# Earlier preparation of attention stack slot 1, and later, split initialisation of the DRAM scratch tensors

A Trainium2 kernel in raw Bass, reviewed for correctness before it was run.

## The reference

~~~python
import numpy as np
import jax
import jax.numpy as jnp
def _softmax(x, axis=-1):
    return jax.nn.softmax(x, axis=axis)
def _gelu(x):
    return jax.nn.gelu(x, approximate=True)
def _silu(x):
    return jax.nn.silu(x)
def _sigmoid(x):
    return jax.nn.sigmoid(x)
def _layernorm(x, axis=-1, eps=1e-05):
    m = jnp.mean(x, axis=axis, keepdims=True)
    v = jnp.var(x, axis=axis, keepdims=True)
    return (x - m) / jnp.sqrt(v + eps)
def _scatter_add(tgt, idx, src, axis=0):
    return tgt.at[idx].add(src)
def _segment_sum(src, seg, n):
    return jax.ops.segment_sum(src, seg, n)
kernel_name = 'mk_hybrid_d1_jaxref_r8_86414c'
def setup_inputs(seed: int=0):
    np.random.seed(seed)
    _w = jnp.asarray
    def _L0_attn_a_setup():
        import jax, jax.numpy as jnp
        import numpy as np
        D_MODEL = 256
        NUM_HEADS = 16
        HEAD_DIM = D_MODEL // NUM_HEADS
        SCALE = HEAD_DIM ** (-0.5)
        ALPHA = 1.0
        key = jax.random.key(seed)
        ks = jax.random.split(key, 9)
        B, T = (2, 256)
        s = 0.02
        w = lambda k: jax.random.normal(k, (D_MODEL, D_MODEL), jnp.float32) * s
        b = lambda k: jax.random.normal(k, (D_MODEL,), jnp.float32) * s
        return {'x': jax.random.normal(ks[0], (B, T, D_MODEL), jnp.float32), 'q_w': w(ks[1]), 'q_b': b(ks[2]), 'k_w': w(ks[3]), 'k_b': b(ks[4]), 'v_w': w(ks[5]), 'v_b': b(ks[6]), 'o_w': w(ks[7]), 'o_b': b(ks[8])}
    _L0_attn_a_in = _L0_attn_a_setup()
    def _L0_attn_b_setup():
        import jax, jax.numpy as jnp
        import numpy as np
        D_MODEL = 256
        HEADS = 16
        HEAD_DIM = D_MODEL // HEADS
        key = jax.random.key(seed)
        ks = jax.random.split(key, 9)
        s = 1.0 / np.sqrt(D_MODEL)
        return {'input_sequences': jax.random.normal(ks[0], (4, 256, D_MODEL), jnp.float32), 'Wq': jax.random.normal(ks[1], (D_MODEL, D_MODEL), jnp.float32) * s, 'bq': jax.random.normal(ks[2], (D_MODEL,), jnp.float32) * 0.01, 'Wk': jax.random.normal(ks[3], (D_MODEL, D_MODEL), jnp.float32) * s, 'bk': jax.random.normal(ks[4], (D_MODEL,), jnp.float32) * 0.01, 'Wv': jax.random.normal(ks[5], (D_MODEL, D_MODEL), jnp.float32) * s, 'bv': jax.random.normal(ks[6], (D_MODEL,), jnp.float32) * 0.01, 'Wo': jax.random.normal(ks[7], (D_MODEL, D_MODEL), jnp.float32) * s, 'bo': jax.random.normal(ks[8], (D_MODEL,), jnp.float32) * 0.01}
    _L0_attn_b_in = _L0_attn_b_setup()
    def _L0_ffn_setup():
        import jax, jax.numpy as jnp
        import numpy as np
        D_MODEL = 256
        D_HIDDEN = 176
        NUM_SHARED = 2
        NUM_ROUTED = 32
        TOP_K = 6
        def _expert_apply(xf, w1, b1, w2, b2):
            return jnp.maximum(xf @ w1 + b1, 0.0) @ w2 + b2
        key = jax.random.key(seed)
        ks = jax.random.split(key, 11)
        d, h = (D_MODEL, D_HIDDEN)
        s1 = 1.0 / np.sqrt(d)
        s2 = 1.0 / np.sqrt(h)
        x = jax.random.normal(ks[0], (2, 256, d), dtype=jnp.float32)
        sw1 = jax.random.uniform(ks[1], (NUM_SHARED, d, h), jnp.float32, -s1, s1)
        sb1 = jax.random.uniform(ks[2], (NUM_SHARED, h), jnp.float32, -s1, s1)
        sw2 = jax.random.uniform(ks[3], (NUM_SHARED, h, d), jnp.float32, -s2, s2)
        sb2 = jax.random.uniform(ks[4], (NUM_SHARED, d), jnp.float32, -s2, s2)
        rw1 = jax.random.uniform(ks[5], (NUM_ROUTED, d, h), jnp.float32, -s1, s1)
        rb1 = jax.random.uniform(ks[6], (NUM_ROUTED, h), jnp.float32, -s1, s1)
        rw2 = jax.random.uniform(ks[7], (NUM_ROUTED, h, d), jnp.float32, -s2, s2)
        rb2 = jax.random.uniform(ks[8], (NUM_ROUTED, d), jnp.float32, -s2, s2)
        router_w = jax.random.uniform(ks[9], (d, NUM_ROUTED), jnp.float32, -s1, s1)
        router_b = jax.random.uniform(ks[10], (NUM_ROUTED,), jnp.float32, -s1, s1)
        return {'x': x, 'sw1': sw1, 'sb1': sb1, 'sw2': sw2, 'sb2': sb2, 'rw1': rw1, 'rb1': rb1, 'rw2': rw2, 'rb2': rb2, 'router_w': router_w, 'router_b': router_b}
    _L0_ffn_in = _L0_ffn_setup()
    _d = {'L0_attn_a_x': _L0_attn_a_in['x'], 'L0_attn_a_q_w': _L0_attn_a_in['q_w'], 'L0_attn_a_q_b': _L0_attn_a_in['q_b'], 'L0_attn_a_k_w': _L0_attn_a_in['k_w'], 'L0_attn_a_k_b': _L0_attn_a_in['k_b'], 'L0_attn_a_v_w': _L0_attn_a_in['v_w'], 'L0_attn_a_v_b': _L0_attn_a_in['v_b'], 'L0_attn_a_o_w': _L0_attn_a_in['o_w'], 'L0_attn_a_o_b': _L0_attn_a_in['o_b'], 'L0_attn_b_Wq': _L0_attn_b_in['Wq'], 'L0_attn_b_bq': _L0_attn_b_in['bq'], 'L0_attn_b_Wk': _L0_attn_b_in['Wk'], 'L0_attn_b_bk': _L0_attn_b_in['bk'], 'L0_attn_b_Wv': _L0_attn_b_in['Wv'], 'L0_attn_b_bv': _L0_attn_b_in['bv'], 'L0_attn_b_Wo': _L0_attn_b_in['Wo'], 'L0_attn_b_bo': _L0_attn_b_in['bo'], 'L0_ffn_sw1': _L0_ffn_in['sw1'], 'L0_ffn_sb1': _L0_ffn_in['sb1'], 'L0_ffn_sw2': _L0_ffn_in['sw2'], 'L0_ffn_sb2': _L0_ffn_in['sb2'], 'L0_ffn_rw1': _L0_ffn_in['rw1'], 'L0_ffn_rb1': _L0_ffn_in['rb1'], 'L0_ffn_rw2': _L0_ffn_in['rw2'], 'L0_ffn_rb2': _L0_ffn_in['rb2'], 'L0_ffn_router_w': _L0_ffn_in['router_w'], 'L0_ffn_router_b': _L0_ffn_in['router_b']}
    _x0 = _d['L0_attn_a_x']
    _d['L0_attn_a_x'] = jax.random.normal(jax.random.fold_in(jax.random.key(seed), 1), (4, 1024, 256), dtype=_x0.dtype)
    del _x0
    return _d
def reference(L0_attn_a_x, L0_attn_a_q_w, L0_attn_a_q_b, L0_attn_a_k_w, L0_attn_a_k_b, L0_attn_a_v_w, L0_attn_a_v_b, L0_attn_a_o_w, L0_attn_a_o_b, L0_attn_b_Wq, L0_attn_b_bq, L0_attn_b_Wk, L0_attn_b_bk, L0_attn_b_Wv, L0_attn_b_bv, L0_attn_b_Wo, L0_attn_b_bo, L0_ffn_sw1, L0_ffn_sb1, L0_ffn_sw2, L0_ffn_sb2, L0_ffn_rw1, L0_ffn_rb1, L0_ffn_rw2, L0_ffn_rb2, L0_ffn_router_w, L0_ffn_router_b):
    def _L0_attn_a_ref(x, q_w, q_b, k_w, k_b, v_w, v_b, o_w, o_b):
        import jax, jax.numpy as jnp
        import numpy as np
        D_MODEL = 256
        NUM_HEADS = 16
        HEAD_DIM = D_MODEL // NUM_HEADS
        SCALE = HEAD_DIM ** (-0.5)
        ALPHA = 1.0
        B, T, D = x.shape
        H, HD = (NUM_HEADS, HEAD_DIM)
        def proj_split(w, bias):
            y = x @ w.T + bias
            return y.reshape(B, T, H, HD).transpose(0, 2, 1, 3).reshape(B * H, T, HD)
        Q = proj_split(q_w, q_b)
        K = proj_split(k_w, k_b)
        V = proj_split(v_w, v_b)
        S = jnp.einsum('hid,hjd->hij', K, Q) * SCALE
        idx = jnp.arange(T)
        delta = idx[:, None] - idx[None, :]
        decay = jnp.where(delta < 0, 0.0, -delta.astype(jnp.float32) ** ALPHA)
        S = jnp.where(delta < 0, -jnp.inf, S) + decay
        C = jax.nn.softmax(S, axis=-1)
        attn = jnp.einsum('hij,hjd->hid', C, V)
        attn = attn.reshape(B, H, T, HD).transpose(0, 2, 1, 3).reshape(B, T, D)
        return attn @ o_w.T + o_b
    def _L0_attn_b_ref(input_sequences, Wq, bq, Wk, bk, Wv, bv, Wo, bo):
        import jax, jax.numpy as jnp
        import numpy as np
        D_MODEL = 256
        HEADS = 16
        HEAD_DIM = D_MODEL // HEADS
        B, S, D = input_sequences.shape
        q = input_sequences @ Wq + bq
        k = input_sequences @ Wk + bk
        v = input_sequences @ Wv + bv
        q = q.reshape(B, S, HEADS, HEAD_DIM).transpose(0, 2, 1, 3)
        k = k.reshape(B, S, HEADS, HEAD_DIM).transpose(0, 2, 1, 3)
        v = v.reshape(B, S, HEADS, HEAD_DIM).transpose(0, 2, 1, 3)
        scores = jnp.einsum('bhqd,bhkd->bhqk', q, k) / np.sqrt(HEAD_DIM).astype(np.float32)
        causal = jnp.tril(jnp.ones((S, S), dtype=bool))
        scores = jnp.where(causal, scores, -jnp.inf)
        weights = jax.nn.softmax(scores, axis=-1)
        ctx = jnp.einsum('bhqk,bhkd->bhqd', weights, v)
        ctx = ctx.transpose(0, 2, 1, 3).reshape(B, S, D)
        return ctx @ Wo + bo
    def _L0_ffn_ref(x, sw1, sb1, sw2, sb2, rw1, rb1, rw2, rb2, router_w, router_b):
        import jax, jax.numpy as jnp
        import numpy as np
        D_MODEL = 256
        D_HIDDEN = 176
        NUM_SHARED = 2
        NUM_ROUTED = 32
        TOP_K = 6
        def _expert_apply(xf, w1, b1, w2, b2):
            return jnp.maximum(xf @ w1 + b1, 0.0) @ w2 + b2
        B, S, d = x.shape
        flat = x.reshape(-1, d)
        T = flat.shape[0]
        def sh_body(acc, p):
            w1, b1, w2, b2 = p
            return (acc + _expert_apply(flat, w1, b1, w2, b2), None)
        shared_out, _ = jax.lax.scan(sh_body, jnp.zeros_like(flat), (sw1, sb1, sw2, sb2))
        shared_out = shared_out / NUM_SHARED
        logits = flat @ router_w + router_b
        probs = jax.nn.softmax(logits, axis=-1)
        topk_p, topk_i = jax.lax.top_k(probs, TOP_K)
        topk_p = topk_p / jnp.sum(topk_p, axis=-1, keepdims=True)
        gates = jnp.zeros((T, NUM_ROUTED), dtype=flat.dtype)
        gates = gates.at[jnp.arange(T)[:, None], topk_i].add(topk_p)
        def r_body(acc, p):
            w1, b1, w2, b2, g = p
            return (acc + g[:, None] * _expert_apply(flat, w1, b1, w2, b2), None)
        routed_out, _ = jax.lax.scan(r_body, jnp.zeros_like(flat), (rw1, rb1, rw2, rb2, gates.T))
        return (shared_out + routed_out).reshape(B, S, d)
    x = L0_attn_a_x
    x = x + _L0_attn_a_ref(_layernorm(x, axis=-1), L0_attn_a_q_w, L0_attn_a_q_b, L0_attn_a_k_w, L0_attn_a_k_b, L0_attn_a_v_w, L0_attn_a_v_b, L0_attn_a_o_w, L0_attn_a_o_b)
    x = x + _L0_ffn_ref(_layernorm(x, axis=-1), L0_ffn_sw1, L0_ffn_sb1, L0_ffn_sw2, L0_ffn_sb2, L0_ffn_rw1, L0_ffn_rb1, L0_ffn_rw2, L0_ffn_rb2, L0_ffn_router_w, L0_ffn_router_b)
    x = x + _L0_attn_b_ref(_layernorm(x, axis=-1), L0_attn_b_Wq, L0_attn_b_bq, L0_attn_b_Wk, L0_attn_b_bk, L0_attn_b_Wv, L0_attn_b_bv, L0_attn_b_Wo, L0_attn_b_bo)
    x = x + _L0_ffn_ref(_layernorm(x, axis=-1), L0_ffn_sw1, L0_ffn_sb1, L0_ffn_sw2, L0_ffn_sb2, L0_ffn_rw1, L0_ffn_rb1, L0_ffn_rw2, L0_ffn_rb2, L0_ffn_router_w, L0_ffn_router_b)
    return x
_drawn_inputs = setup_inputs
def setup_inputs(seed=0):
    import zlib
    import numpy as np
    out = dict(_drawn_inputs(seed))
    spreads = {}
    factors = {'L0_attn_a_q_w': 6.829,
     'L0_attn_a_q_b': 64.0,
     'L0_attn_a_k_w': 6.67,
     'L0_attn_a_k_b': 32.486,
     'L0_attn_a_v_b': 4.581,
     'L0_attn_b_bq': 40.595,
     'L0_attn_b_bk': 64.0,
     'L0_attn_b_bv': 4.886,
     'L0_attn_b_bo': 5.038,
     'L0_ffn_rb1': 4.636}
    for name, (base, spread) in spreads.items():
        noise = np.random.default_rng([zlib.crc32(name.encode()), seed]).standard_normal(out[name].shape)
        drawn = base * np.exp(spread * noise) if base else spread * noise
        out[name] = jnp.asarray(drawn.astype(out[name].dtype))
    for name, factor in factors.items():
        out[name] = (out[name] * factor).astype(out[name].dtype)
    return out
~~~

## The kernel before

This version passed the check below.

Parts that the change does not touch are left out, as marked.

~~~python
from contextlib import ExitStack
import numpy as np
import concourse.bass as bass
from concourse import mybir
F32 = mybir.dt.float32
F32R = mybir.dt.float32r
BF16 = mybir.dt.bfloat16
U32 = mybir.dt.uint32
ALU = mybir.AluOpType
ACT = mybir.ActivationFunctionType
AX = mybir.AxisListType
ds = bass.ds
P = 128
B, T, D = 4, 1024, 256
H, HD = 16, 16
NL = 2
NTOK = B * T
NT = NTOK // P
BLK = 512
NBLK = NTOK // BLK
TPB = BLK // P
KD = D // P
EPS = 1e-5
NEG = -(2.0 ** 100)
NE, NSH, TOPK, HID = 32, 2, 6, 176
NCS = 3
HIDS = NCS * P
HC = HID // 2
HB = 97
TT, TJ = 384, 3
NTILE = 96
RW = 320
ID = D + NE
TRASH = TT
REG0 = TRASH + TOPK * P
STRIDE = NTOK + TT
NROWS = REG0 + NE * STRIDE
ROUTE = (("base", NE), ("trash", 8), ("ids", NT))
TABLE = (("lincl", NE * NE), ("thr", 11), ("tau", 1), ("tau_rows", 1))
W1, W2 = KD * HID, 2 * D
W2ROWS = 112
EARLY = 10
UPB = T // BLK
HG = 4
NU = B * H // HG
NQB = T // P
SROWS = 68
NPHASE = 4
ENGINES = 5
# ... lines 50 to 88 left out
MAX_JOBS = max_jobs()
SLOTS = exp_slots()
NJ, NS = len(MAX_JOBS), len(SLOTS)
MAX_SLOTS = 8
OUT0_AT = NJ * 7 // MAX_SLOTS
LAYER_TASKS = out_task(NU - 1, 1) + 1 + 16
JOB_BANKS = (4, 5, 7)
CHAIN = 205
XB = KD * 2 * BLK
def task_bank(n):
    return JOB_BANKS[n % 3]
PRODUCTS = ((0, 0), (0, 1), (1, 0))
Q_SCALE = HD ** -0.5
def build(nc, a, out):
    qks = nc.dram_tensor("qks_scratch", (2, 2, NU, 64, T), F32, kind="Internal").ap()
    vds = nc.dram_tensor("v_scratch", (NU, P, NQB, HG * 32), F32, kind="Internal").ap()
    xd = nc.dram_tensor("x_scratch", (NTOK, D), F32, kind="Internal").ap()
    xtd = nc.dram_tensor("xT_scratch", (NBLK, P, XB), F32, kind="Internal").ap()
    rows = nc.dram_tensor("expert_rows", (NROWS, RW), F32, kind="Internal").ap()
    acc = [nc.dram_tensor(f"expert_sum{i}", (NTOK + TT, D), F32, kind="Internal").ap() for i in range(2)]
    wsd = nc.dram_tensor("shared_weights_scratch", (P, NCS * 512), F32, kind="Internal").ap()
    tabd = nc.dram_tensor("tile_table_scratch", (P, 2), U32, kind="Internal").ap()
    w2d = nc.dram_tensor("w2_scratch", (NE, W2ROWS, W2), F32, kind="Internal").ap()
    rows_scratch = nc.dram_tensor("rows_scratch", (NL, 2, SROWS - 48, T), F32, kind="Internal").ap()
    ctx = ExitStack()
    with ctx:
        def sb(name, shape, dt):
            return ctx.enter_context(nc.sbuf_tensor(name, shape, dt))
        def sem(name):
            return ctx.enter_context(nc.semaphore(name))
# ... lines 119 to 160 left out
        pexp = work[:, 8192:12288].rearrange("p (r h t) -> p r h t", r=4, h=2)
        xn = work[:, 8192:10240].rearrange("p (r t d) -> p r t d", r=2, t=TPB)
        fqk = work[:, 0:2048].rearrange("p (r f t) -> p r f t", r=2, f=2)
        vst = work[:, 2048:6144].rearrange("p (r t h c) -> p r t h c", r=2, t=TPB, h=H)
        vf = work[:, 6144:8192].rearrange("p (r f t) -> p r f t", r=2, f=2)
        mask32 = work[:, 0:4 * P].rearrange("p (m k) -> p m k", m=4)
# ... lines 167 to 170 left out
        tmp = x[:, 0:1024]
        rowb = [x[:, 4096:6656].rearrange("p (r t w) -> p r t w", r=2, t=TPB)] * (B - 1) + [
            work[:, 3584:6144].rearrange("p (r t w) -> p r t w", r=2, t=TPB)]
        ysum = work[:, 6144:8192].rearrange("p (r t) -> p r t", r=2)
        hbuf = work[:, 8192:9728].rearrange("p (r t) -> p r t", r=3)
        ysb = work[:, 9728:10752].rearrange("p (f t) -> p f t", f=KD)
        raw = split[:, 12288:13824].bitcast(F32).rearrange("p (r n) -> p r n", r=3)
        w1raw = work[:, 0:NE * W1]
        osb = sb("osb", [P, BLK], F32)
        sv = osb[:, 0:320].rearrange("p (s t) -> p s t", s=10)
        summ = split[:, 8192:16384].bitcast(F32).rearrange("p (q n) -> p q n", q=4)
# ... lines 182 to 207 left out
        ps = ctx.enter_context(nc.psum_tensor("ps", [P, 8, BLK], F32))
# ... lines 209 to 215 left out
        s_wload, s_wsplit = sem("qkv_weights_loaded"), sem("qkv_weights_split")
        s_pj, s_pf = sem("proj_ready"), sem("proj_evacuated")
        s_ph, s_pl, s_pd = sem("qk_hi_done"), sem("qk_lo_done"), [sem(f"qk_stored{r}") for r in range(2)]
        s_vt, s_vs, s_vd = sem("v_transposed"), sem("v_staged"), [sem(f"v_stored{r}") for r in range(2)]
        s_rows = [sem(f"constant_rows_loaded{r}") for r in range(3)]
        s_zero = [sem(f"stack_zeroed{r}") for r in range(3)]
        s_zq = sem("first_query_stack_zeroed")
        s_vl = [sem(f"values_loaded{r}") for r in range(3)]
# ... lines 224 to 237 left out
        s_h, s_r, s_hg, s_hi, s_lo = (sem("hidden_ready"), sem("relu_done"),
                                      sem("gated_done"), sem("hidden_hi_done"), sem("hidden_lo_done"))
        s_init, s_b1h = sem("scratch_initialised"), sem("shared_bias_halved")
        s_pos = sem("row_indices_ready")
        s_tab, s_tst, s_tld = sem("tile_table_ready"), sem("tile_table_stored"), sem("tile_table_loaded")
# ... lines 243 to 262 left out
        def x_part(blk, k, s):
            return xT[:, ds(blk * XB + (k * 2 + s) * BLK, BLK)]
        def x_parts(blk, s):
            return xT[:, ds(blk * XB, XB)].rearrange("p (k s t) -> p k s t", k=KD, s=2)[:, :, s, :]
        def apart(e):
            e.sem_inc(s_apart, 1)
        def phase_end(e, L, n):
            apart(e)
            e.drain().then_inc(s_phase, 1)
            e.wait_ge(s_phase, (L * NPHASE + n + 1) * ENGINES)
            apart(e)
        @block.sync
        def _(sp):
            xv = x[:, :].rearrange("p (t d) -> p t d", d=D)
            xin = a["x"].rearrange("b (t p) d -> p (b t) d", p=P)
            def load_input(q):
                sp.dma_start(xv[:, 8 * q:8 * q + 8, :], xin[:, 8 * q:8 * q + 8, :]).then_inc(s_x[q], 16)
            def load_sums(q):
                sp.dma_start(xv[:, 8 * q:8 * q + 8, :], acc[0][q * T:(q + 1) * T]
                             .rearrange("(t p) d -> p t d", p=P)).then_inc(s_cl[q], 16)
                sp.dma_start(summ[:, q].rearrange("p (t d) -> p t d", d=D),
                             acc[1][q * T:(q + 1) * T].rearrange("(t p) d -> p t d", p=P)).then_inc(s_cl[q], 16)
            load_input(0)
            sp.dma_start(ident[:, :], a["ident"]).then_inc(s_const, 16)
            sp.dma_start(mask32, a["masks"].rearrange("m p k -> p m k")).then_inc(s_const, 16)
            sp.dma_start(rwraw, a["rw"].rearrange("(k p) e -> p k e", p=P)).then_inc(s_const, 16)
            for L in range(NL):
                for m in range(3):
                    sp.dma_start(wraw[:, m], a["wqkv"][L, m].rearrange("(k p) n -> p k n", p=P)).then_inc(s_wload, 16)
                sp.dma_start(bqkv, a["bqkv"][L]).then_inc(s_wload, 16)
                sp.dma_start(bo, a["bo"][L:L + 1].partition_broadcast(P).rearrange("p o d -> p (o d)")).then_inc(s_bo, 16)
                for q in range(1, 4):
                    if L:
                        load_sums(q)
                    else:
                        load_input(q)
                if L == 0:
                    sp.dma_start(rows_scratch, a["rows"]).then_inc(s_rowc, 16)
                    sp.dma_start(w2d, a["w2r"]).then_inc(s_init, 16)
                    sp.dma_start(wsd, a["wsh"]).then_inc(s_init, 16)
                    sp.dma_start(rows[0:TT], a["pads"]).then_inc(s_init, 16)
                    for i in range(2):
                        sp.dma_start(acc[i][NTOK:NTOK + TT].rearrange("(j p) d -> p j d", p=P),
                                     a["zeros"].unsqueeze(1).broadcast_to([P, TJ, D])).then_inc(s_init, 16)
                def store_batch(b):
                    for r in range(2):
                        n = L * NBLK + b * 2 + r
                        sp.wait_ge(s_pl, n * 4 + 4 + 4)
                        apart(sp)
                        for m in range(2):
                            for s in range(2):
                                sp.dma_start(
                                    qks[m, s, ds(b * HG, HG), :, r * BLK:(r + 1) * BLK]
                                    .rearrange("(f e) w t -> (e w) f t", f=2),
                                    qkst[:, r, m, s].bitcast(F32)).then_inc(s_pd[r], 16)
                        sp.wait_ge(s_vs, n + 1 + 1)
                        for u in range(HG):
                            sp.dma_start(
                                vds[b * HG + u, :, r * TPB:(r + 1) * TPB, :],
                                vst[:, r, :, HG * u:HG * u + HG, :].rearrange("p t h c -> p t (h c)")
                            ).then_inc(s_vd[r], 16)
                def load_rows(r):
                    sp.wait_ge(s_zero[r], (L + 1) * (1 if r == 0 else 2))
                    if r == 0:
                        sp.wait_ge(s_zq, L + 1)
                    for o in range(2):
                        sp.dma_start(stack32[48:SROWS, r, o], rows_scratch[L, o].unsqueeze(1)
                                     .broadcast_to([SROWS - 48, HG, T])).then_inc(s_rows[r], 16)
                def load_stack(u, r):
                    for o in range(2):
                        for g, s in enumerate(((0, 0, 1), (0, 1, 0))[o]):
                            sp.dma_start(stack32[16 * g:16 * g + 16, r, o],
                                         qks[o, s, u].rearrange("(h w) t -> w h t", h=HG)).then_inc(s_stk[r], 16)
                    sp.wait_ge(s_rows[r], (L + 1) * 32)
                    sp.dma_start(stack32[66:68, r, 0], rows_scratch[L, 0, 0:2].unsqueeze(1)
                                 .broadcast_to([2, HG, T])).then_inc(s_stk[r], 16)
                def load_values(u, r):
                    sp.dma_start(vreg[:, r], vds[u].rearrange("p t (h c) -> p t h c", h=HG)).then_inc(s_vl[r], 16)
                def load_unit(u, r):
                    sp.wait_ge(s_pv, (L * NU + u - 2) * NS + 2)
                    load_stack(u, r)
                    load_values(u, r)
                with sp.Fori(0, B - 1) as b:
                    store_batch(b)
                sp.wait_ge(s_rowc, 16)
                load_rows(0)
                for r in range(2):
                    sp.wait_ge(s_pd[r], (L * B + 1) * 64 + 64)
                load_stack(0, 0)
                store_batch(B - 1)
                phase_end(sp, L, 0)
                for r in range(2):
                    sp.wait_ge(s_pd[r], (L * B + B) * 64 + 64)
                    sp.wait_ge(s_vd[r], (L * B + B) * 64 + 64)
                TASKS = L * LAYER_TASKS
                def load_neg_max(u):
                    sp.wait_ge(s_mr, TASKS + max_task(u) + 1 + 3)
                    for s in range(2):
                        sp.dma_start(stack32[66 + s:67 + s, u % 3, 0].rearrange("p h t -> p (h t)"),
                                     mhl[:, s, :].bitcast(F32)).then_inc(s_mrow, 16)
                def load_x_blocks(b):
                    for r in range(2):
                        at = (b * 2 + r) * BLK
                        sp.dma_start(xb[:, r], xd[at:at + BLK].rearrange("(t p) d -> p t d", p=P)).then_inc(s_xbl, 16)
                def store_x_blocks(b):
                    sp.wait_ge(s_mr, TASKS + route_task(b, 7) + 1 + 3)
                    apart(sp)
                    for r in range(2):
                        at = (b * 2 + r) * BLK
                        sp.dma_start(acc[0][at:at + BLK].rearrange("(t p) d -> p t d", p=P), xb[:, r]).then_inc(s_xps, 16)
                def store_xT(b, r):
                    sp.wait_ge(s_mr, TASKS + route_task(b, 9 + 3 * r) + 1 + 3)
                    apart(sp)
                    sp.dma_start(xtd[b * 2 + r], xr.rearrange("p k s t -> p (k s t)").bitcast(F32)).then_inc(s_xts[r], 16)
                def load_w1(first, last):
                    sp.dma_start(w1raw[:, first * W1:last * W1].rearrange("p (e n) -> p e n", n=W1),
                                 a["w1r"][first:last].rearrange("e p n -> p e n")).then_inc(s_wr1, 16)
                def load_w2(first, last):
                    sp.dma_start(w2raw[:, first * W2:last * W2].rearrange("p (e n) -> p e n", n=W2),
                                 w2d[first:last].rearrange("e p n -> p e n")).then_inc(s_wr2, 16)
                def load_shared_xT(blk):
                    r = blk % 2
                    if blk >= 2:
                        sp.wait_ge(s_h, (L * NBLK + blk - 2) * NCS + NCS)
                        apart(sp)
                    sp.dma_start(xs[:, r].rearrange("p k s t -> p (k s t)").bitcast(F32), xtd[blk]).then_inc(s_xsl[r], 16)
                load_neg_max(0)
                load_values(0, 0)
                for r in (1, 2):
                    load_rows(r)
                    load_stack(r, r)
                    load_values(r, r)
                for u in range(NU):
                    if u < NU - 1:
                        load_neg_max(u + 1)
                    if u < NU - 3:
                        load_unit(u + 3, u % 3)
                    if u == 0:
                        sp.wait_ge(s_init, 80)
                        sp.wait_ge(s_bod, (L + 1) * NT)
                        sp.dma_start(xd.rearrange("(t p) d -> p t d", p=P), xv).then_inc(s_xst, 16)
                    for e in range(2 * u, 2 * u + 2):
                        sp.dma_start(rows[REG0 + e * STRIDE:REG0 + e * STRIDE + TT], a["pads"]).then_inc(s_pad, 16)
                    if u == 2:
                        sp.wait_ge(s_xst, (L + 1) * 16)
                        sp.dma_start(wo.rearrange("p (k n) -> p k n", k=KD),
                                     a["wo"][L].rearrange("(k p) n -> p k n", p=P)).then_inc(s_rtc, 16)
                        sp.dma_start(rb, a["rb"].partition_broadcast(P).rearrange("p o e -> p (o e)")).then_inc(s_rtc, 16)
                        sp.dma_start(route, a["route"]).then_inc(s_rtc, 16)
                    if u % 4 == 0 and u:
                        store_x_blocks(u // 4 - 1)
                    if u % 4 == 1 and u >= 4:
                        store_xT(u // 4 - 1, 0)
                    if u % 4 == 2 and u >= 4:
                        store_xT(u // 4 - 1, 1)
                    if u % 4 == 3:
                        if u > 3:
                            sp.wait_ge(s_xps, (L * NBLK + u // 4 * 2) * 16)
                            sp.wait_ge(s_xnb, L * NBLK + u // 4 * 2)
                            apart(sp)
                        load_x_blocks(u // 4)
                    if u == 12:
                        load_w1(0, EARLY)
                sp.wait_ge(s_pv, (L * NU + NU - 3) * NS + NS + 2)
                apart(sp)
                sp.dma_start(raw.rearrange("p r n -> p (r n)"), wsd).then_inc(s_raw, 16)
                sp.dma_start(b1, a["b1"]).then_inc(s_shared, 16)
                load_w2(16, 24)
                load_w2(27, 32)
                sp.wait_ge(s_pv, (L * NU + NU - 2) * NS + NS + 2)
                for r in range(2):
                    sp.wait_ge(s_xts[r], (L * B + B - 1) * 16)
# ... lines 435 to 441 left out
                def store_shared(blk):
                    r = blk % 2
                    sp.wait_ge(s_ya, (L * NBLK + blk) * 2 + 2 + 1)
                    apart(sp)
                    sp.dma_start(acc[1][blk * BLK:(blk + 1) * BLK].rearrange("(t p) d -> p t d", p=P),
                                 ysum[:, r].rearrange("p (t d) -> p t d", d=D)).then_inc(s_yss[r], 16)
                load_shared_xT(2)
# ... lines 449 to 467 left out
                apart(sp)
                sp.dma_start(tab.rearrange("o (t c) -> o t c", c=2), tabd.unsqueeze(0)).then_inc(s_tld, 16)
                for blk in range(4, NBLK):
                    store_shared(blk)
                load_w2(24, 27)
                for r in range(2):
                    sp.wait_ge(s_disp[r], (L + 1) * (NBLK // 2 * TPB * TOPK * 16))
                    apart(sp)
                load_w1(EARLY, 17)
# ... lines 477 to 484 left out
                def load_tile(i, j):
                    t, r, G = i * 6 + j, j % 3, L * NTILE + i * 6 + j
                    e = sp.value_load(tab[0:1, ds(t * 2, 1)], min_val=0, max_val=NE - 1)
                    at = sp.value_load(tab[0:1, ds(t * 2 + 1, 1)], min_val=0, max_val=NROWS - TT)
                    sp.wait_ge(s_ttp, G + 1)
                    apart(sp)
# ... lines 491 to 493 left out
                    apart(sp)
                    sp.dma_start(xrow[:, r], rows[ds(at, TT), :].rearrange("(p j) w -> p j w", j=TJ)
                                 ).then_inc(s_xr[r], 16)
                    sp.dma_start(b1e[0:HC, r, :], a["b1r"][ds(e, 1)].rearrange("o p c -> p (o c)")
                                 ).then_inc(s_xr[r], 16)
                with sp.Fori(0, NTILE // 6) as i:
# ... lines 500 to 513 left out
        def _(dve):
            v = nc.vector
            dve.sem_inc(s_xl, 2)
            dve.sem_inc(s_vs, 1)
            dve.sem_inc(s_mr, 3)
            dve.sem_inc(s_lo, 3)
# ... lines 520 to 529 left out
            def statistics(tile, tiles):
                for j in range(tiles):
                    last = v.bn_stats(stat[:, ds(tile + j, 1), :].rearrange("p t s -> p (t s)"),
                                      x[:, ds((tile + j) * D, D)])
                return last
            dve.wait_ge(s_const, 48)
# ... lines 536 to 543 left out
            with dve.Fori(0, NL) as L:
# ... lines 545 to 608 left out
                def qkv_block(b, r, ahead):
                    blk = b * 2 + r
                    n = L * NBLK + blk
                    dve.wait_ge(s_pd[r], (L * B + b) * 64 + 64)
                    for m in range(2):
                        for f in range(2):
                            dve.wait_ge(s_pf, n * 6 + m * 2 + f + 1 + 2)
                            v.tensor_copy(qkst[:, r, m, 0, f], fqk[:, m, f]).then_inc(s_ph, 1)
                    if ahead > 2:
                        if r:
                            input_scales(b + 2)
                        normalise_block(blk + 3, 1 - r)
                    if ahead > 1:
                        x_lo(blk + 2, r)
                    dve.wait_ge(s_vd[r], (L * B + b) * 64 + 64)
                    dve.wait_ge(s_vt, n + 1 + 2)
                    for f in range(2):
                        last = v.tensor_copy(vst[:, r, :, 8 * f:8 * f + 8, 0:HD],
                                             ps[:, 6 + f, :].rearrange("p (t h c) -> p t h c", t=TPB, h=8))
                    last.then_inc(s_vs, 1)
                    if r == 0 and b < B - 2:
                        input_var(b + 2)
# ... lines 631 to 633 left out
                for r in range(2):
                    qkv_block(B - 2, r, 3 - r)
                dve.wait_ge(s_pj, (L * NBLK + 4) * 6)
                v.memset(stack32[64:P, 0, 0], 0.0).then_inc(s_zq, 1)
                for r in range(2):
                    qkv_block(B - 1, r, 1 - r)
                TASKS = L * LAYER_TASKS
# ... lines 641 to 648 left out
                def split_max(u):
# ... lines 650 to 659 left out
                    linked()
                    v.tensor_tensor(mhl[:, 1, :], rows, mhl[:, 0, :].bitcast(F32), ALU.subtract).then_inc(s_mr, 1)
                def normalise(u, qt):
                    n = out_task(u, qt)
# ... lines 664 to 669 left out
                    v.tensor_tensor(
                        work[:, at:at + 4 * P].rearrange("p (q c) -> p q c", q=4)[:, :, 0:P // 2]
                        .rearrange("p q (h c) -> p q h c", h=HG),
                        o[:, :, :, 0:HD], rd.unsqueeze(3).broadcast_to([P, 4, HG, HD]), ALU.mult).then_inc(s_mr, 1)
                def merge_batch(b):
                    def transposed(r, k):
# ... lines 676 to 699 left out
                def normalise_rows(b, r):
                    if 0 < b < B - 1:
                        dve.wait_ge(s_disp[r], (L * B + b) * (TPB * TOPK * 16))
                        apart(dve)
                    for j in range(TPB):
# ... lines 705 to 720 left out
                def logits(b, r):
                    n = route_task(b, 10 + 3 * r)
                    dve.wait_ge(s_mj, TASKS + n + 1)
                    v.tensor_tensor(lgt[:, r * TPB:(r + 1) * TPB, :],
                                    ps[:, task_bank(n), 0:TPB * NE].rearrange("p (t e) -> p t e", e=NE),
                                    rb.unsqueeze(1).broadcast_to([P, TPB, NE]), ALU.add).then_inc(s_mr, 1)
                def shift_logits(b):
                    dve.wait_ge(s_mr, TASKS + route_task(b, 13) + 1 + 3)
# ... lines 729 to 764 left out
                def place_rows(b):
                    n = route_task(b, 14)
                    dve.wait_ge(s_mj, TASKS + n + 1)
                    v.tensor_tensor(cand[:, :, 0:NE], ps[:, task_bank(n), 0:8 * NE].rearrange("p (t e) -> p t e", e=NE),
                                    base.unsqueeze(1).broadcast_to([P, 8, NE]), ALU.add).then_inc(s_mr, 1)
                    dve.wait_ge(s_mr, TASKS + n + 1 + 3)
                    link(v.scalar_tensor_tensor(cand[:, :, 0:NE], lgt, 0.0, cand[:, :, 0:NE], ALU.is_gt, ALU.mult))
# ... lines 772 to 777 left out
                    if 0 < b < B - 1:
                        for r in range(2):
                            dve.wait_ge(s_disp[r], (L * B + b) * (TPB * TOPK * 16))
                            apart(dve)
                    v.tensor_copy(posu[b], top.rearrange("p t e -> p (t e)"))
# ... lines 783 to 884 left out
                def out_copy(blk, f):
# ... lines 886 to 889 left out
                    dve.wait_ge(s_yt, (L * NBLK + blk) * 2 + f + 1 + 1)
                    v.tensor_copy(ysum[:, r, f * BLK:f * BLK + BLK], ps[:, 6, :]).then_inc(s_ya, 1)
                def shared_step(k):
                    for c in range(NCS):
# ... lines 894 to 930 left out
                def tile_front(i, j):
# ... lines 932 to 935 left out
                    apart(dve)
                    v.tensor_copy(w1e[:, r, 0, :], w1raw[:, ds(e * W1, W1)]).then_inc(s_wp, 1)
                    dve.wait_ge(s_xr[r3], (L * (NTILE // 3) + i * 2 + j // 3 + 1) * 32)
                    apart(dve)
# ... lines 940 to 956 left out
                def tile_w2(e, i, j):
# ... lines 958 to 960 left out
                    apart(dve)
                    v.tensor_copy(w2e[0:HB, r3, 0, :], w2raw[0:HB, ds(e * W2, W2)]).then_inc(s_wp, 1)
                    dve.wait_ge(s_wp, G * 2 + 2)
                    apart(dve)
# ... lines 965 to 992 left out
        def _(act):
# ... lines 994 to 1001 left out
            with act.Fori(0, NL) as L:
# ... lines 1003 to 1008 left out
                def qkv_block(b, r, ahead):
                    n = L * NBLK + b * 2 + r
                    for m in range(3):
                        if m == 2 and r and b < B - 2:
                            root(L * (2 * B) + b + 2, sv[:, :, 8 * b + 16:8 * b + 24])
                        for f in range(2):
                            j = m * 2 + f
                            act.wait_ge(s_pj, n * 6 + j + 1)
                            if m < 2:
                                act.wait_ge(s_pl, n * 4 + j + 1)
                            elif f == 0:
                                act.wait_ge(s_vt, n + 1)
# ... lines 1021 to 1036 left out
                TASKS = L * LAYER_TASKS
# ... lines 1038 to 1045 left out
                def step(u):
                    U = L * NU + u
                    for s, (qt, kb, w) in enumerate(SLOTS):
                        act.wait_ge(s_pv, U * NS + s + 1)
                        for h in range(2):
                            act.wait_ge(s_st, (U * NS + s) * 2 + h + 1)
                            c.activation(pexp[:, (s % 2) * 2 + h, :, BLK - w:], ps[:, 2 * h:2 * h + 2, BLK - w:],
                                         ACT.Exp).then_inc(s_pe, 1)
                        if s == 4:
# ... lines 1055 to 1063 left out
                def relu(blk, c):
                    Q = (L * NBLK + blk) * NCS + c
# ... lines 1066 to 1071 left out
                def copy_out(blk):
                    Y = L * NBLK + blk
# ... lines 1074 to 1092 left out
                def tile_x_hi(i, j):
# ... lines 1094 to 1097 left out
                    apart(act)
                    c.activation(xe[:, r, 0, :].rearrange("p (k t) -> p k t", k=KD), ps[:, 0:2, 0:TT],
                                 ACT.Copy).then_inc(s_txh, 1)
                def tile_relu(i, j):
# ... lines 1102 to 1105 left out
                    for k in range(2):
                        act.wait_ge(s_th, G * 2 + k + 1 + 4)
                        apart(act)
                        c.activation(hf[0:HC, r, k, :], ps[0:HC, 2 + k, 0:TT], ACT.Relu,
                                     bias=b1e[0:HC, r3, k:k + 1]).then_inc(s_trl, 1)
                    act.wait_ge(s_trl, G * 2 + 2 + 6)
# ... lines 1112 to 1115 left out
                def tile_gate(i, j):
# ... lines 1117 to 1119 left out
                    if not (isinstance(i, int) and i * 6 + j < 3):
                        act.wait_ge(s_add[(j + 1) % 2], (L * (NTILE // 2) + i * 3 + (j - 1) // 2) * 48)
                        apart(act)
                    for k in range(TJ):
                        act.wait_ge(s_ty, G * 3 + k + 1 + 6)
                        apart(act)
# ... lines 1126 to 1139 left out
                for j in range(6):
                    tile_step(NTILE // 6 - 1, j, last=j == 5)
                tile_gate(NTILE // 6 - 1, 5)
                phase_end(act, L, 3)
        @block.gpsimd
        def _(pool):
            p = nc.gpsimd
            pool.sem_inc(s_pl, 4)
            pool.sem_inc(s_ca[2], 1)
            pool.sem_inc(s_ca[3], 1)
            for r in range(2):
                pool.sem_inc(s_pd[r], 64)
                pool.sem_inc(s_vd[r], 64)
            with pool.Fori(0, NL) as L:
                def qk_lo(b, r):
                    for m in range(2):
                        for f in range(2):
                            pool.wait_ge(s_ph, (L * NBLK + b * 2 + r) * 4 + m * 2 + f + 1)
                            p.tensor_tensor(qkst[:, r, m, 1, f], fqk[:, m, f], qkst[:, r, m, 0, f].bitcast(F32),
                                            ALU.subtract).then_inc(s_pl, 1)
                with pool.Fori(0, B - 1) as b:
                    for r in range(2):
                        qk_lo(b, r)
                pool.wait_ge(s_pj, (L * NBLK + 4) * 6)
                pool.wait_ge(s_pl, (L * NBLK + 6) * 4 + 4)
                apart(pool)
                p.memset(stack32[64:P, 0, 1], 0.0).then_inc(s_zero[0], 1)
                pool.wait_ge(s_zero[0], L + 1)
                for r in range(2):
                    qk_lo(B - 1, r)
                phase_end(pool, L, 0)
                for r in (1, 2):
                    if r == 2:
                        for s in range(2):
                            pool.wait_ge(s_pd[s], (L * B + B) * 64 + 64)
                        apart(pool)
                    for o in range(2):
                        p.memset(stack32[64:P, r, o], 0.0).then_inc(s_zero[r], 1)
                pool.wait_ge(s_bo, L * 16 + 16)
                pool.wait_ge(s_zero[2], (L + 1) * 2)
                apart(pool)
                with pool.Fori(0, NT) as t:
                    xt = x[:, ds(t * D, D)]
                    p.tensor_tensor(xt, xt, bo, ALU.add).then_inc(s_bod, 1)
                def dispatch(b):
                    pool.wait_ge(s_pos, L * B + b + 1)
                    apart(pool)
                    for t in range(2 * TPB):
                        for k in range(TOPK):
                            pool.indirect_dma_start(
                                rows, bass.IndirectOffsetOnAxis(ap=posu[b][:, t * 8 + k:t * 8 + k + 1], axis=0),
                                rowb[b][:, t // TPB, t % TPB, :], None).then_inc(s_disp[t // TPB], 16)
                for b in range(B - 2):
                    dispatch(b)
                for c in range(NCS):
                    pool.wait_ge(s_wh, L * NCS + c + 1)
                    p.tensor_tensor(w1s[:, c, :, 1, :], raw[:, c, 0:256].rearrange("p (k n) -> p k n", k=KD),
                                    w1s[:, c, :, 0, :].bitcast(F32), ALU.subtract)
                    p.tensor_tensor(w2s[:, c, 1, :], raw[:, c, 256:512], w2s[:, c, 0, :].bitcast(F32),
                                    ALU.subtract).then_inc(s_wl, 1)
                phase_end(pool, L, 1)
                dispatch(B - 2)
                dispatch(B - 1)
                phase_end(pool, L, 2)
                p.memset(he[64:P].bitcast(F32).rearrange("p r s n -> p (r s n)"), 0.0).then_inc(s_ones, 1)
                pool.wait_ge(s_ones, L * 2 + 1)
                apart(pool)
                p.memset(he[96:HB, :, 0, :].bitcast(F32), 1.0).then_inc(s_ones, 1)
                def tile_add(i, j):
                    r, r3, G = j % 2, j % 3, L * NTILE + i * 6 + j
                    pool.wait_ge(s_gsel, G + 1 + 3)
                    if not (isinstance(i, int) and i * 6 + j < 2):
                        pool.wait_ge(s_add[r], (L * (NTILE // 2) + i * 3 + j // 2) * 48)
                        apart(pool)
                    for k in range(TJ):
                        pool.wait_ge(s_tev, G * 3 + k + 1 + 6)
                        apart(pool)
                        pool.indirect_dma_start(
                            acc[r], bass.IndirectOffsetOnAxis(ap=idx[:, j, k:k + 1], axis=0),
                            ye[:, r3, k, :], None, compute_op=ALU.add).then_inc(s_add[r], 16)
                for j in range(6):
# ... lines 1221 to 1230 left out
        def _(pe):
# ... lines 1232 to 1241 left out
            with pe.Fori(0, NL) as L:
                def transpose_x(blk, r):
                    pe.wait_ge(s_xn, L * NBLK + blk + 1)
                    pe.wait_ge(s_xl, L * NBLK + blk + 1)
                    for f in range(KD):
                        for j in range(TPB):
                            last = tr(ps[:, 2 + 2 * r + f, j * P:j * P + P], xn[:, r, j, f * P:f * P + P], ident[:, :])
                    last.then_inc(s_tp, 1)
                def qkv_block(b, r, ahead):
# ... lines 1251 to 1253 left out
                    for m in range(3):
                        for f in range(2):
                            j = m * 2 + f
                            pe.wait_ge(s_pf, n * 6 + j + 1)
                            for e, (ws, xs) in enumerate(PRODUCTS):
                                for k in range(KD):
                                    last = mm(ps[:, j % 2, :], wqkv[:, m, k, ws, f * P:f * P + P],
                                              x_part(blk, k, xs), start=e == 0 and k == 0,
                                              stop=e == 2 and k == KD - 1)
                            last.then_inc(s_pj, 1)
                    if ahead:
                        transpose_x(blk + 2, r)
                    pe.wait_ge(s_pf, n * 6 + 6 + 2)
                    pe.wait_ge(s_vs, n + 1)
                    for f in range(2):
                        for j in range(TPB):
                            last = tr(ps[:, 6 + f, j * P:j * P + P], vf[:, r, f, j * P:j * P + P], ident[:, :])
                    last.then_inc(s_vt, 1)
# ... lines 1272 to 1280 left out
                TASKS = L * LAYER_TASKS
                def task_free(n):
                    pe.wait_ge(s_mr, TASKS + n + 1)
                def max_job(u, j):
# ... lines 1285 to 1293 left out
                    if diagonal:
                        last = mm(bank[:, :, w - P:w], identb[:, :],
                                  maskq[:, :].unsqueeze(1).broadcast_to([P, len(heads), P]),
                                  start=False, stop=True, skip_group_check=True)
                    last.then_inc(s_mj, 1)
                def scores(U, r, s, half):
                    qt, kb, w = SLOTS[s]
                    pe.wait_ge(s_pe, (U * NS + s) * 2 + half + 1)
                    for e in range(2):
                        h = 2 * half + e
                        last = mm(ps[:, h, BLK - w:], stack[:, r, 1, h, kb * P:kb * P + P],
                                  stack[:, r, 0, h, (qt + 1) * BLK - w:(qt + 1) * BLK],
                                  start=True, stop=kb < 4 * qt, skip_group_check=True)
                        if kb >= 4 * qt:
                            last = mm(ps[:, h, BLK - w:BLK - w + P], identb[:, :], maskk[:, :], start=False, stop=True,
                                      skip_group_check=True)
                    last.then_inc(s_st, 1)
# ... lines 1311 to 1400 left out
                def step(u):
# ... lines 1402 to 1444 left out
                    transpose_out(u, 1)
                pe.wait_ge(s_vs, L * NBLK + NBLK + 1)
                pe.wait_ge(s_stk[0], stack_count(L, 0, 0))
                for j in range(NJ):
# ... lines 1449 to 1455 left out
                def hidden(blk, c):
                    Q = (L * NBLK + blk) * NCS + c
# ... lines 1458 to 1466 left out
                def summed(blk, c):
                    Y = L * NBLK + blk
# ... lines 1469 to 1478 left out
                def transpose_shared(blk, f):
                    Y = L * NBLK + blk
# ... lines 1481 to 1584 left out
_SHAPES = dict(
# ... lines 1586 to 1640 left out
def kernel(**inputs):
# ... lines 1642 to 1645 left out
    aps = {k: nc.dram_tensor(f"in_{k}", shape, F32, kind="ExternalInput").ap()
           for k, shape in _SHAPES.items()}
    out = nc.dram_tensor("out_0", (B, T, D), F32, kind="ExternalOutput").ap()
# ... lines 1649 to 1652 left out
~~~

## The change

The change shortens the gap between the projection phase and the attention phase. Stack slot 1 is zeroed and filled while the last projection block is still being finished, as slot 0 already was, so that only slot 2 is left for after the phase barrier. The one-time copies into `w2d`, `wsd`, `rows[0:TT]` and the tails of `acc` leave the crowded start of the kernel. They are issued in pieces over the first five attention units, with one wait on their total before the first use.

~~~diff
--- before.py
+++ after.py
@@ -297,31 +297,24 @@
                     else:
                         load_input(q)
                 if L == 0:
                     sp.dma_start(rows_scratch, a["rows"]).then_inc(s_rowc, 16)
-                    sp.dma_start(w2d, a["w2r"]).then_inc(s_init, 16)
-                    sp.dma_start(wsd, a["wsh"]).then_inc(s_init, 16)
-                    sp.dma_start(rows[0:TT], a["pads"]).then_inc(s_init, 16)
-                    for i in range(2):
-                        sp.dma_start(acc[i][NTOK:NTOK + TT].rearrange("(j p) d -> p j d", p=P),
-                                     a["zeros"].unsqueeze(1).broadcast_to([P, TJ, D])).then_inc(s_init, 16)
-                def store_batch(b):
-                    for r in range(2):
-                        n = L * NBLK + b * 2 + r
-                        sp.wait_ge(s_pl, n * 4 + 4 + 4)
-                        apart(sp)
-                        for m in range(2):
-                            for s in range(2):
-                                sp.dma_start(
-                                    qks[m, s, ds(b * HG, HG), :, r * BLK:(r + 1) * BLK]
-                                    .rearrange("(f e) w t -> (e w) f t", f=2),
-                                    qkst[:, r, m, s].bitcast(F32)).then_inc(s_pd[r], 16)
-                        sp.wait_ge(s_vs, n + 1 + 1)
-                        for u in range(HG):
+                def store_block(b, r):
+                    n = L * NBLK + b * 2 + r
+                    sp.wait_ge(s_pl, n * 4 + 4 + 4)
+                    apart(sp)
+                    for m in range(2):
+                        for s in range(2):
                             sp.dma_start(
-                                vds[b * HG + u, :, r * TPB:(r + 1) * TPB, :],
-                                vst[:, r, :, HG * u:HG * u + HG, :].rearrange("p t h c -> p t (h c)")
-                            ).then_inc(s_vd[r], 16)
+                                qks[m, s, ds(b * HG, HG), :, r * BLK:(r + 1) * BLK]
+                                .rearrange("(f e) w t -> (e w) f t", f=2),
+                                qkst[:, r, m, s].bitcast(F32)).then_inc(s_pd[r], 16)
+                    sp.wait_ge(s_vs, n + 1 + 1)
+                    for u in range(HG):
+                        sp.dma_start(
+                            vds[b * HG + u, :, r * TPB:(r + 1) * TPB, :],
+                            vst[:, r, :, HG * u:HG * u + HG, :].rearrange("p t h c -> p t (h c)")
+                        ).then_inc(s_vd[r], 16)
                 def load_rows(r):
                     sp.wait_ge(s_zero[r], (L + 1) * (1 if r == 0 else 2))
                     if r == 0:
                         sp.wait_ge(s_zq, L + 1)
@@ -342,15 +335,19 @@
                     sp.wait_ge(s_pv, (L * NU + u - 2) * NS + 2)
                     load_stack(u, r)
                     load_values(u, r)
                 with sp.Fori(0, B - 1) as b:
-                    store_batch(b)
+                    for r in range(2):
+                        store_block(b, r)
                 sp.wait_ge(s_rowc, 16)
                 load_rows(0)
                 for r in range(2):
                     sp.wait_ge(s_pd[r], (L * B + 1) * 64 + 64)
                 load_stack(0, 0)
-                store_batch(B - 1)
+                store_block(B - 1, 0)
+                load_rows(1)
+                load_stack(1, 1)
+                store_block(B - 1, 1)
                 phase_end(sp, L, 0)
                 for r in range(2):
                     sp.wait_ge(s_pd[r], (L * B + B) * 64 + 64)
                     sp.wait_ge(s_vd[r], (L * B + B) * 64 + 64)
@@ -387,21 +384,30 @@
                         apart(sp)
                     sp.dma_start(xs[:, r].rearrange("p k s t -> p (k s t)").bitcast(F32), xtd[blk]).then_inc(s_xsl[r], 16)
                 load_neg_max(0)
                 load_values(0, 0)
+                load_rows(2)
+                load_stack(2, 2)
                 for r in (1, 2):
-                    load_rows(r)
-                    load_stack(r, r)
                     load_values(r, r)
                 for u in range(NU):
                     if u < NU - 1:
                         load_neg_max(u + 1)
                     if u < NU - 3:
                         load_unit(u + 3, u % 3)
                     if u == 0:
-                        sp.wait_ge(s_init, 80)
                         sp.wait_ge(s_bod, (L + 1) * NT)
                         sp.dma_start(xd.rearrange("(t p) d -> p t d", p=P), xv).then_inc(s_xst, 16)
+                    if L == 0 and u < 4:
+                        sp.dma_start(w2d[8 * u:8 * u + 8], a["w2r"][8 * u:8 * u + 8]).then_inc(s_init, 16)
+                    if L == 0 and u == 4:
+                        sp.dma_start(wsd, a["wsh"]).then_inc(s_init, 16)
+                        sp.dma_start(rows[0:TT], a["pads"]).then_inc(s_init, 16)
+                        for i in range(2):
+                            sp.dma_start(acc[i][NTOK:NTOK + TT].rearrange("(j p) d -> p j d", p=P),
+                                         a["zeros"].unsqueeze(1).broadcast_to([P, TJ, D])).then_inc(s_init, 16)
+                    if L == 0 and u == NU - 1:
+                        sp.wait_ge(s_init, 128)
                     for e in range(2 * u, 2 * u + 2):
                         sp.dma_start(rows[REG0 + e * STRIDE:REG0 + e * STRIDE + TT], a["pads"]).then_inc(s_pad, 16)
                     if u == 2:
                         sp.wait_ge(s_xst, (L + 1) * 16)
@@ -1166,16 +1172,18 @@
                 p.memset(stack32[64:P, 0, 1], 0.0).then_inc(s_zero[0], 1)
                 pool.wait_ge(s_zero[0], L + 1)
                 for r in range(2):
                     qk_lo(B - 1, r)
+                pool.wait_ge(s_pj, (L + 1) * (NBLK * 6))
+                apart(pool)
+                for o in range(2):
+                    p.memset(stack32[64:P, 1, o], 0.0).then_inc(s_zero[1], 1)
                 phase_end(pool, L, 0)
-                for r in (1, 2):
-                    if r == 2:
-                        for s in range(2):
-                            pool.wait_ge(s_pd[s], (L * B + B) * 64 + 64)
-                        apart(pool)
-                    for o in range(2):
-                        p.memset(stack32[64:P, r, o], 0.0).then_inc(s_zero[r], 1)
+                for s in range(2):
+                    pool.wait_ge(s_pd[s], (L * B + B) * 64 + 64)
+                apart(pool)
+                for o in range(2):
+                    p.memset(stack32[64:P, 2, o], 0.0).then_inc(s_zero[2], 1)
                 pool.wait_ge(s_bo, L * 16 + 16)
                 pool.wait_ge(s_zero[2], (L + 1) * 2)
                 apart(pool)
                 with pool.Fori(0, NT) as t:
~~~

## The check

The check is the build for the chip, then a run in the instruction-level simulator with its race detector on. The run must end, and the outputs must be finite and agree with the reference within bounds. The ways it can end:

A. it passes
B. a data race: two accesses to the same memory (SBUF, PSUM or DRAM) that nothing orders, a PSUM bank conflict among them
C. a semaphore race: a wait that different increments can meet, or an increment or clear that is not ordered with a wait and can change what the wait sees
D. deadlock or hang: instructions wait on each other for ever, whether the build finds the cycle, the simulator stops, or the run times out
E. NaN or inf turns up in an output or on the way
F. wrong values: finite, but they differ from the reference by more than the check allows
G. a read of memory that was never written or still holds another tile's data, or an access out of bounds
H. the build refuses the kernel: no space, an operand or instruction that the hardware rules do not allow, or a check of the builder such as low-precision accumulation
I. the chip stops the program with an error

## The review, before the run

**Slot 1 memory.** Offsets visible in the code place slot 1 at columns 8192 to 16383 of `split`. A slot is 2·4·1024 = 8192 columns. `raw` at 12288 and `load_w2(16, 24)` are both released by unit NU-3 = 13, and 13 % 3 = 1. With XB = 2048, these columns hold xT blocks 4 to 7, and also `summ` in layer 1.

**Memset against projections.** The new memset waits on `pool.wait_ge(s_pj, (L + 1) * (NBLK * 6))`. PE increments `s_pj` six times per block and eight blocks run per layer, so 48(L+1) is the last projection of the layer. Matmuls finish in order, so every read of xT is over. The xT writes and the `summ` reads precede those matmuls, because PE needed their results.

**Memset against qkst.** The old code zeroed slot 1 straight after the barrier without waiting for `s_pd`, and it passed, while slot 2 did wait. So `qkst` overlaps slot 2 and not slot 1, and the last `qk_lo` and the block 7 store do not overlap the new memset.

**Stack loads.** `load_rows(1)` waits for `s_zero[1]` at 2(L+1), which is two memsets per layer. It therefore inherits the `s_pj` order for partitions 0 to 63 as well. `s_rowc` was waited for before `load_rows(0)`. `load_stack(1, 1)` reads `qks` of unit 1, which batch 0 wrote. SP has already waited for `s_pd[r]` at (L*B+1)*64+64 on both halves. Rows 66 to 67 are overwritten only after `s_rows[1]` reaches 32(L+1). `s_stk[1]` still receives seven DMAs, so PE's counts hold.

**Deadlock.** SP now stops in `load_rows(1)` before it stores block 7. Pool's memset needs all projections and both `qk_lo` calls of batch 3. DVE's block 7 waits for `s_pd[1]` and `s_vd[1]` at (L*B+3)*64+64, meaning batches 0 to 2, whose stores SP issued inside its `Fori`. The ACT and PE waits shown concern previous blocks and their own evacuations. Nothing on that path needs the block 7 store, so the chain closes.

**After the barrier.** Slot 2 keeps its `s_pd` waits on Pool. `load_values(1, 1)` now follows `load_rows(2)`, which needs only Pool's slot 2 memset, and that depends on stores already issued. `vreg` loads stay behind the barrier.

**Scratch initialisation.** The increments are 4 pieces of `w2d`, then `wsd`, `rows[0:TT]` and 2 tails: 8·16 = 128. This matches `sp.wait_ge(s_init, 128)`, which is the total, so no partial set can satisfy it. The slices 8u to 8u+7 for u = 0..3 cover all 32 experts. The unit loop, shown in full, reads neither `w2d` nor `wsd`; `load_w2` and the `raw` load come after the loop on SP. `tile_add` touches the `acc` tails in phase 3, behind barriers. In layer 1 nothing is rewritten.

**Dispatch against `rows[0:TT]`.** The pads now land at u == 4, closer to `dispatch(0)`. The layout constants start the trash area at TT and the expert regions at REG0, so valid dispatch indices do not reach rows 0 to 383. The per-expert pads were already written alongside dispatch in the version that passed.

**Least trust.** The earlier slot 0 memset on Pool waits for `s_pl` before it and `s_zero[0]` after it. The new one has no self-wait after `qk_lo(B - 1, 1)`. The Trainium skill's GPSIMD page says consecutive Pool instructions are not a barrier between cores. That matters only when one touches bytes another wrote; here the regions are disjoint, SP waits for `s_pl` itself, and the phase drain follows. A waiter on `s_init` in omitted lines would be the other surprise; none is visible.

**Numerics, shapes.** Values are unchanged, and apart from the `w2d` copy, now in four pieces, so are the operand shapes.

Chances: A 87%, B 5%, C 2%, D 2%, E 0.5%, F 1%, G 1%, H 1%, I 0.5%.

Forecast: A

## The result

The version failed with a data race.

~~~text
RaceCondition: Serialization hazard (Pool instruction with Q7 core 4 writing SBUF partitions 64-79 then Pool instruction with Q7 core 0 writing SBUF partitions 64-79): the earlier instruction is Pool instruction #40 and engine Pool is only synchronized with Pool instructions through #36 when the current instruction issues; two Q7 cores both reading, or both writing, the same 16 SBUF partitions at the same time can corrupt data and hang the Pool engine (seen on trn2 hardware). Make the Pool engine wait for the earlier instruction's completion before it issues the current one.
Earlier instruction:
I-12612 :  PL TensorTensor wait:S[qk_hi_done]>=R[Pool_tmp_12609] out=[dt.float32r@split_set+27136:[[30720, 128], [1, 512]]] in=[dt.float32@work_set+1536:[[12288, 128], [1, 512]], dt.float32@split_set+26112:[[30720, 128], [1, 512]]] op=AluOpType.subtract  update:S[qk_lo_done]++1
Current instruction:
I-12617 :  PL Memset out=[dt.float32@split_set+1974272:[[30720, 64], [1, 4096]]] mode=Const constant=0  update:S[stack_zeroed1]++1
~~~

## The repair

A later version passed the same check. Against the failing version:

~~~diff
--- before.py
+++ after.py
@@ -1168,18 +1168,19 @@
                         qk_lo(b, r)
                 pool.wait_ge(s_pj, (L * NBLK + 4) * 6)
                 pool.wait_ge(s_pl, (L * NBLK + 6) * 4 + 4)
                 apart(pool)
                 p.memset(stack32[64:P, 0, 1], 0.0).then_inc(s_zero[0], 1)
                 pool.wait_ge(s_zero[0], L + 1)
                 for r in range(2):
                     qk_lo(B - 1, r)
                 pool.wait_ge(s_pj, (L + 1) * (NBLK * 6))
+                pool.wait_ge(s_pl, (L + 1) * (NBLK * 4) + 4)
                 apart(pool)
                 for o in range(2):
                     p.memset(stack32[64:P, 1, o], 0.0).then_inc(s_zero[1], 1)
                 phase_end(pool, L, 0)
                 for s in range(2):
                     pool.wait_ge(s_pd[s], (L * B + B) * 64 + 64)
                 apart(pool)
                 for o in range(2):
                     p.memset(stack32[64:P, 2, o], 0.0).then_inc(s_zero[2], 1)
~~~

## Why

**The fault.** The change moves Pool's slot 1 memsets from behind the phase barrier to directly after `qk_lo(B - 1, r)`. The only wait between them is `pool.wait_ge(s_pj, (L + 1) * (NBLK * 6))`. That wait concerns the tensor engine's projections, not Pool's own subtractions.

**Reading the message.** The current instruction writes `split_set+1974272`. A row is 30720 elements and 64·30720 = 1966080, so this is partition 64, column 8192, 4096 wide. It is `stack32[64:P, 1, 0]`, the first new memset.

The earlier instruction increments `qk_lo_done`, which is `s_pl`. Its input `work_set+1536` is `fqk[:, 1, 1]`, so m = 1 and f = 1. The hi and lo parts lie 1024 apart (26112 and 27136), which gives strides of 2048 for m and 4096 for r. If r were 0, `qkst` would start at 23552 and end at 31744, past the row. So r is 1, and this is the last subtraction of a block with r = 1. Program order makes it the last one of `qk_lo(B - 1, 1)`.

The two writes share no bytes: columns 27136 to 27647 against 8192 to 12287. The checker objects to cores and partitions. The subtraction starts at partition 0, and by the message core 4 writes partitions 64-79. The memset starts at partition 64, and by the message core 0 writes the same partitions. Nothing orders one after the other.

**Why the `s_pj` wait does not help.** Pool is "only synchronized with Pool instructions through #36", four short of #40. Four is the number of subtractions in one `qk_lo` call. ScalarE evacuates a block's q and k only after `act.wait_ge(s_pl, n * 4 + j + 1)`. Pool pre-increments `s_pl` by 4, so block 7 of layer 0 requires at most 28 real increments, which are those of blocks 0 to 6. PE's final projections wait for those evacuations through `s_pf`. Reaching 48(L+1) on `s_pj` can therefore prove blocks 0 to 6 finished and says nothing about block 7. This fits #37 to #40 being block 7's four subtractions. The start value and the increments of `s_pf` are in omitted lines, so the last link is inferred from its name and from `+ 2` in the waits shown.

**Why the old version passed.** The slot 1 memsets came after `phase_end(pool, L, 0)`, which drains Pool and waits on `s_phase`. The early slot 0 memset had both guards: `s_pl` at `(L * NBLK + 6) * 4 + 4` before it, and `s_zero[0]` after it.

**The repair.** The one added line is `pool.wait_ge(s_pl, (L + 1) * (NBLK * 4) + 4)`. In layer 0 this is 36: the initial 4 plus 8 blocks of 4 subtractions. It is the full count, so it cannot be met until block 7's last subtraction has completed. It orders the two instructions and so cures the hazard. It cannot deadlock, because it waits on Pool's own earlier work. The second memset and the later slot 2 memsets start at the same partition as the first, and the drain in `phase_end` still follows.

The repair changes nothing else, and that version passed. So the earlier slot 1 loads, the split scratch initialisation and the total of 128 on `s_init` are not at fault. The runs do not show whether the overlap would change any value.

## On a chip

Probably harmful when the two instructions overlap in time: the tool message says two Q7 cores writing the same 16 partitions at once can corrupt data and hang the Pool engine, and that this was seen on trn2 hardware. The Trainium skill's "GPSIMD Engine Reference" supports the overlap, since one core may start the next Pool instruction while others still finish the last. The write-against-write damage and the assignment of partitions 64-79 to core 0 rest on the message alone (that page's general mapping would give them to core 4), and no chip run of this kernel is shown.

## The review in hindsight

The review named the right place under "Least trust": the new memset has no self-wait after `qk_lo(B - 1, 1)`. It then closed the point with "That matters only when one touches bytes another wrote; here the regions are disjoint", and gave B only 5%. The stale-read rule was taken as the only hazard between Pool instructions; a clash of cores on shared partitions was not considered.

The other two reasons given do not order the pair. "SP waits for `s_pl` itself" holds back SP, not Pool, and "the phase drain follows" comes after the memsets.

The code gave the clue. In the version before, at each visible change of start partition between Pool's compute instructions, Pool either drains in `phase_end` or waits on its own semaphore: `s_pl` before the slot 0 memset, `s_zero[0]` after it, `s_zero[2]` before the adds on `x`, and `s_ones` between the two `he` memsets. The slot 0 waits guard columns disjoint from `qkst`, so bytes alone do not explain them. The new memset copied the slot 0 pattern without its `s_pl` guard.

The checks on `s_init`, deadlock and slot 1 memory stand with the repaired version's pass.

## What to carry to other kernels

When GpSimd work is moved out from behind a drain or barrier, compare the start partition of each instruction with those of the earlier Pool instructions not yet waited for. If they differ and both instructions read, or both write, the same block of 16 partitions, make Pool wait for the earlier one's completion, or drain explicitly, even when the columns are disjoint. A wait on another engine's semaphore orders Pool against itself only as far as that engine's own dependencies reach, so trace it to the last increment. When a new step copies a guarded pattern, account for each of its waits and recompute the counts for the new place.
